# A change to a kernel

A Trainium2 kernel in raw Bass. Each change is traced through the code before it is run; then its result is given, and at the end why.

## The inputs

From the reference program:

~~~python
kernel_name = 'mk_xattn_seq_d2_seqx_r4_4c130d'
~~~

The reference program's inputs, by name, type and shape:

~~~text
x: float32 [4, 512, 512]
ctx_2048: float32 [4, 512, 512]
L0_xattn_ln1_w: float32 [512]
L0_xattn_ln1_b: float32 [512]
L0_xattn_ln2_w: float32 [512]
L0_xattn_ln2_b: float32 [512]
L0_xattn_maa_x: float32 [512]
L0_xattn_maa_w1: float32 [512, 160]
L0_xattn_maa_w2: float32 [5, 32, 512]
L0_xattn_maa_stack: float32 [5, 512]
L0_xattn_time_decay: float32 [512]
L0_xattn_decay_w1: float32 [512, 64]
L0_xattn_decay_w2: float32 [64, 512]
L0_xattn_faaaa: float32 [32, 16]
L0_xattn_Wr: float32 [512, 512]
L0_xattn_Wk: float32 [512, 512]
L0_xattn_Wv: float32 [512, 512]
L0_xattn_Wg: float32 [512, 512]
L0_xattn_Wo: float32 [512, 512]
L0_xattn_gn_w: float32 [512]
L0_xattn_gn_b: float32 [512]
L0_xattn_ffn_maa_k: float32 [512]
L0_xattn_ffn_maa_r: float32 [512]
L0_xattn_ffn_Wk: float32 [512, 512]
L0_xattn_ffn_Wr: float32 [512, 512]
L0_xattn_ffn_Wv: float32 [512, 512]
L1_xattn_ln1_w: float32 [512]
L1_xattn_ln1_b: float32 [512]
L1_xattn_ln2_w: float32 [512]
L1_xattn_ln2_b: float32 [512]
L1_xattn_maa_x: float32 [512]
L1_xattn_maa_w: float32 [512]
L1_xattn_maa_k: float32 [512]
L1_xattn_maa_v: float32 [512]
L1_xattn_maa_r: float32 [512]
L1_xattn_maa_g: float32 [512]
L1_xattn_maa_w1: float32 [512, 160]
L1_xattn_maa_w2: float32 [5, 32, 512]
L1_xattn_time_decay: float32 [512]
L1_xattn_decay_w1: float32 [512, 64]
L1_xattn_decay_w2: float32 [64, 512]
L1_xattn_faaaa: float32 [32, 16, 1]
L1_xattn_Wr: float32 [512, 512]
L1_xattn_Wk: float32 [512, 512]
L1_xattn_Wv: float32 [512, 512]
L1_xattn_Wg: float32 [512, 512]
L1_xattn_Wo: float32 [512, 512]
L1_xattn_gn_w: float32 [512]
L1_xattn_gn_b: float32 [512]
L1_xattn_fmaa_k: float32 [512]
L1_xattn_fmaa_r: float32 [512]
L1_xattn_fWk: float32 [512, 512]
L1_xattn_fWr: float32 [512, 512]
L1_xattn_fWv: float32 [512, 512]
~~~

## The kernel

This version passes the check below. Parts that the changes do not touch are left out, as marked.

~~~python
import numpy as np
import concourse.bass as bass
from concourse import mybir
from contextlib import ExitStack
F32 = mybir.dt.float32
ALU = mybir.AluOpType
ACT = mybir.ActivationFunctionType
P = 128
LAYERS, B, T, C = 2, 4, 512, 512
H, S = 32, 16
CT, TT = C // P, T // P
DM, DD, NF = 32, 64, 5
EPS = 1e-5
VG = 4
Q = P // VG
GROUPS = S // VG
SLOTS = 3
NGROUP = CT * GROUPS
BW, BK, BR, BV, BG = range(NF)
# ... lines 20 to 22 left out
GNW, GNB, LN2W, LN2B, FMK, FMR = range(6)
NVF = 6
WK, WR, WV, WG = range(4)
WO, FK, FR, FV = range(4)
FSLOT = {WO: 0, FK: 1, FR: 0, FV: 1}
# ... lines 28 to 45 stand in the diff
    def __init__(self, sem, per, primed=0):
        self.sem, self.per, self.primed = sem, per, primed
    def at(self, it, n):
        return it * self.per + (n + self.primed)
def build(nc, x, weights_a, weights_f, maa_w1, maa_w2, decay_w1, decay_w2, vectors_a, vectors_f, prev, s0, consts, out):
    ctx = ExitStack()
    with ctx:
        def sb(name, shape):
            return ctx.enter_context(nc.sbuf_tensor(name, shape, F32))
        def flag(name, per=1, primed=0):
            return Flag(ctx.enter_context(nc.semaphore(name)), per, primed)
        wa = sb("wa", [P, 4, CT, C])
        wf = sb("wf", [P, 2, CT, C])
# ... lines 59 to 66 left out
        pv = sb("pv", [P, B, 2, CT])
        st0 = sb("st0", [P, B, CT, S])
        xres = sb("xres", [P, TT, C])
        xa = sb("xa", [P, CT, T + 1])
        sx = sb("sx", [P, CT, T])
        ya = sb("ya", [P, CT, T + 1])
        gate = sb("gate", [P, CT, T])
# ... lines 74 to 76 left out
        kk = sb("kk", [P, CT, T])
        hid = sb("hid", [P, T])
        hid2 = sb("hid2", [P, T])
        kt = sb("kt", [P, 2, T])
        rt = sb("rt", [P, 2, T])
        vt = sb("vt", [P, 2, T])
        wt = sb("wt", [P, 2, T])
        ring = sb("ring", [P, SLOTS, VG, T])
# ... lines 85 to 92 left out
        power = sb("power", [P, TT])
        rstd = sb("rstd", [P, 2, TT])
        eps = sb("eps", [P, 1])
        srow = sb("srow", [P, CT, S])
        xn = mix_k
        xxx = mix_k
        mix_w = ring[:, 2]
        mix_r = xa[:, :, 1:]
        mix_g = sx
        MIXED = {BW: mix_w, BV: mix_v, BK: mix_k, BR: mix_r, BG: mix_g}
        yg = ya[:, :, 1:]
        sig = mix_v
# ... lines 105 to 111 stand in the diff
        py = [ctx.enter_context(nc.psum_tensor(f"py{i}", [P, 512], F32)) for i in range(2)]
        pbonus = ctx.enter_context(nc.psum_tensor("pbonus", [P, 512], F32))
        pvar = ctx.enter_context(nc.psum_tensor("pvar", [P, 512], F32))
        side = [py[0], pbonus]
        full = [flag(f"work_full{b}", PER_BANK[b], primed=1) for b in range(WORK)]
        side_full = [flag(f"side_full{b}", len(SIDE) // 2) for b in range(2)]
        consts_in = flag("consts_in")
        gates_passed = flag("gates_passed")
        power_ready = flag("power_ready")
        zeros_ready = flag("zeros_ready")
# ... lines 122 to 128 stand in the diff
        xn_in = flag("xn_in", 16)
        xres_in = flag("xres_in", 16, primed=16)
        stats_done = [flag(f"stats_done{i}", TT) for i in range(2)]
        moments_done = [flag(f"moments_done{i}", TT) for i in range(2)]
        vareps_ready = [flag(f"vareps_ready{i}") for i in range(2)]
        rstd_done = [flag(f"rstd_done{i}") for i in range(2)]
        normed_ready = [flag(f"normed_ready{i}", TT) for i in range(2)]
# ... lines 136 to 146 left out
        k_ready = flag("k_ready", CT)
        r_ready = flag("r_ready", CT)
        v_ready = flag("v_ready", CT)
        rk_ready = flag("rk_ready", CT)
        bonus_sum = flag("bonus_sum", CT)
        uv_ready = flag("uv_ready", CT)
# ... lines 153 to 156 left out
        rs_ready = flag("rs_ready", NGROUP * 3)
        reduced = flag("reduced", NGROUP)
# ... lines 159 to 164 left out
        yn_ready = flag("yn_ready", CT)
        affine_done = flag("affine_done", CT)
        gate_ready = flag("gate_ready", CT, primed=1)
        yz_done = flag("yz_done", CT)
# ... lines 169 to 176 stand in the diff
        rr_ready = flag("rr_ready", TT)
# ... lines 178 to 183 stand in the diff
            ahead = CT if c == 0 else 0
            LEFT["w", c] = exp_done, ahead + c + 1
            LEFT["k", c] = k_ready, ahead + c + 1
            LEFT["r", c] = r_ready, ahead + c + 1
# ... lines 188 to 194 stand in the diff
            LEFT["fr", t] = rr_ready, t + 1
            LEFT["fv", t] = gated_done, t + 1
        for i, job in enumerate(MIXES):
            LEFT[job] = mterm_done, i + 1
        LEFT["maa_hidden",] = hid_ready, 1
        LEFT["hidden2",] = hid2_ready, 1
        out_t = out.rearrange("b (i p) c -> b p i c", p=P)
        x_t = x.rearrange("b (i p) c -> b p i c", p=P)
        def bank(it, job):
            return work[START[job] if it is None else BANK[job]]
        def side_bank(job):
            return side[SIDE_BANK[job]]
        def pass_gate(engine):
            engine.sem_inc(gates_passed.sem, 1)
        def take(engine, it, job):
            if it is None:
                engine.wait_ge(full[START[job]].sem, 1)
            else:
                engine.wait_ge(full[BANK[job]].sem, full[BANK[job]].at(it, TURN[job] + 1))
# ... lines 214 to 222 left out
        def _(sp):
            def load_attention(layer):
                layers = bass.ds(layer % LAYERS, 1)
                sp.dma_start(va[:], vectors_a[layers][0]).then_inc(small_in.sem, 16)
                sp.dma_start(mw1[:], maa_w1[layers][0]).then_inc(small_in.sem, 16)
                sp.dma_start(mw2[:], maa_w2[layers][0]).then_inc(small_in.sem, 16)
                sp.dma_start(dw1[:], decay_w1[layers][0]).then_inc(small_in.sem, 16)
                sp.dma_start(dw2[:], decay_w2[layers][0]).then_inc(small_in.sem, 16)
                for i in (WV, WK, WR, WG):
                    sp.dma_start(wa[:, i], weights_a[layers][0, :, i]).then_inc(weights_a_in.sem, 16)
            def load_f(layer, which):
                slot = FSLOT[which]
                sp.dma_start(wf[:, slot], weights_f[bass.ds(layer, 1)][0, :, which]).then_inc(slot_in[slot].sem, 16)
# ... lines 236 to 241 stand in the diff
                sp.dma_start(vf[:], vectors_f[bass.ds(layer, 1)][0]).then_inc(vectors_f_in.sem, 16)
                with sp.Fori(0, B) as b:
                    it = layer * B + b
                    before = (it + (LAYERS * B - 1)) // B % LAYERS
# ... lines 246 to 259 stand in the diff
                            load_f(layer, WO)
                        if j >= SLOTS:
                            sp.wait_ge(reduced.sem, reduced.at(it, j - SLOTS + 1))
                        for i in range(VG):
                            sp.dma_start(ring[:, j % SLOTS, i], spread(c, VG * q + i)).then_inc(vb_in[j % SLOTS].sem, 16)
                    take(sp, it, ("fv", TT - 1))
                    pass_gate(sp)
                    load_f(layer, FK)
                sp.wait_ge(gate_ready.sem, gate_ready.at(layer * B + (B - 1), CT))
                pass_gate(sp)
# ... lines 270 to 282 stand in the diff
            for b in range(B - 1):
                act.dma_start(out[b], x[b]).then_inc(home.sem, 16)
            act.wait_ge(consts_in.sem, 3 * 16)
            act.wait_ge(power_ready.sem, 2)
            def leave(it, job, dst, func, done, **kw):
                take(act, it, job)
                nc.scalar.activation(dst, bank(it, job)[:], func, **kw).then_inc(done.sem, 1)
            def leave_w(it, of, c):
                leave(it, ("w", c), wt[:, c % 2], ACT.Exp, exp_done, bias=va[:, TDECAY, c:c + 1])
                act.wait_ge(exp_done.sem, exp_done.at(of, c + 1))
                nc.scalar.activation(wt[:, c % 2], wt[:, c % 2], ACT.Exp, scale=-1.0).then_inc(w_ready.sem, 1)
            def leave_tile(it, name, c, dst, done):
                leave(it, (name, c), dst[:, c % 2], ACT.Identity, done)
            def leave_gate(it, c):
                leave(it, ("g", c), gate[:, c], ACT.Identity, gate_ready)
            def sigmoid(it, lo, hi):
                act.wait_ge(gate_ready.sem, gate_ready.at(it, hi))
                nc.scalar.activation(sig[:, lo:hi], gate[:, lo:hi], ACT.Sigmoid).then_inc(sig_ready.sem, 1)
            def receptance(it):
                for t in range(TT):
# ... lines 303 to 310 stand in the diff
                if c > 0:
                    act.wait_ge(var_ready.sem, var_ready.at(it, c))
                nc.scalar.activation(sq[:], py[c % 2][:], ACT.Identity).then_inc(raw_ready.sem, 1)
            def square(it, c):
                act.wait_ge(centred.sem, centred.at(it, c + 1))
                nc.scalar.activation(sq[:], py[c % 2][:], ACT.Square).then_inc(sq_ready.sem, 1)
            def deviation(it, c):
                act.wait_ge(var_ready.sem, var_ready.at(it, c + 1))
                if c > 0:
                    act.wait_ge(yz_done.sem, yz_done.at(it, c))
                nc.scalar.activation(yn[:], pvar[:], ACT.Ln, bias=eps[:, 0:1]).then_inc(yln_done.sem, 1)
                act.wait_ge(yln_done.sem, yln_done.at(it, c + 1))
                nc.scalar.activation(yn[:], yn[:], ACT.Exp, scale=-0.5).then_inc(ystd_done.sem, 1)
            def affine(it, c):
                act.wait_ge(yn_ready.sem, yn_ready.at(it, c + 1))
                nc.scalar.activation(yn[:], yn[:], ACT.Identity, scale=vf[:, GNW, c:c + 1],
                                     bias=vf[:, GNB, c:c + 1]).then_inc(affine_done.sem, 1)
# ... lines 328 to 330 left out
            def attention_tiles(of, row):
                act.wait_ge(small_in.sem, small_in.at(of // B, 5 * 16))
                nc.scalar.copy(xa[:, :, 0], row).then_inc(prev_ready[0].sem, 1)
                for c in range(CT):
                    take_side(act, of, ("xa", c))
                    normed_tile(xa, c, side_bank(("xa", c)), xa_ready, va, LN1W, LN1B)
            def hidden(of):
                take_side(act, of, ("maa_hidden",))
                nc.scalar.activation(hid[:], side_bank(("maa_hidden",))[:], ACT.Tanh).then_inc(hid_ready.sem, 1)
            def hidden2(of):
                take_side(act, of, ("hidden2",))
                nc.scalar.activation(hid2[0:DD + DM], side_bank(("hidden2",))[0:DD + DM, :], ACT.Tanh).then_inc(hid2_ready.sem, 1)
            attention_tiles(0, pv[:, 0, 1])
            hidden(0)
            hidden2(0)
            leave_w(None, 0, 0)
            leave_tile(None, "v", 0, vt, v_ready)
            leave_tile(None, "k", 0, kt, k_ready)
            leave_tile(None, "r", 0, rt, r_ready)
            act.wait_ge(home.sem, 16 * (B - 1))
            with act.Fori(0, LAYERS) as layer:
                with act.Fori(0, B) as b:
# ... lines 353 to 412 stand in the diff
            act.wait_ge(xn_in.sem, 16 * (1 + LAYERS * B))
        @block.gpsimd
        def _(pool):
            nc.gpsimd.memset(power[:], -0.5).then_inc(power_ready.sem, 1)
# ... lines 417 to 422 left out
            with pool.Fori(0, LAYERS * B) as it:
                root(it + 1, 0)
                root(it, 1)
        @block.vector
        def _(dve):
# ... lines 428 to 433 stand in the diff
                dve.wait_ge(stats_done[half].sem, stats_done[half].at(it, TT))
                pass_gate(dve)
                for t in range(TT):
                    nc.vector.bn_aggr(mv[:, half, t], stats[:, half, t]).then_inc(moments_done[half].sem, 1)
                dve.wait_ge(moments_done[half].sem, moments_done[half].at(it, TT))
                nc.vector.tensor_scalar(vareps[:, half], mv[:, half, :, 1], EPS, None, ALU.add).then_inc(vareps_ready[half].sem, 1)
            def normalise(it, half, src, dst):
                dve.wait_ge(rstd_done[half].sem, rstd_done[half].at(it, 1))
                for t in range(TT):
                    nc.vector.tensor_scalar(dst[:, t], src[:, t], mv[:, half, t, 0:1], rstd[:, half, t:t + 1],
                                            ALU.subtract, ALU.mult).then_inc(normed_ready[half].sem, 1)
# ... lines 445 to 462 left out
            def mix_add(of, i):
                f, c = MIX_ORDER[i]
                dve.wait_ge(mterm_done.sem, mterm_done.at(of, i + 1))
                nc.vector.tensor_tensor(MIXED[f][:, c], scratch[i % 2], xa[:, c, 1:], ALU.add).then_inc(mix_ready.sem, 1)
            def mix(of, lo, hi):
                for i in range(lo, hi):
                    mix_term(of, i, i - 1)
                    if i > lo:
                        mix_add(of, i - 1)
                mix_add(of, hi - 1)
            def mix_pair(of, c):
                i = MIX_ORDER.index((BR, c))
                mix_term(of, i, i)
                mix_term(of, i + 1, i)
                dve.wait_ge(mterm_done.sem, mterm_done.at(of, i + 2))
                mix_add(of, i + 1)
                mix_add(of, i)
            def ynorm(it, c):
                dve.wait_ge(ystd_done.sem, ystd_done.at(it, c + 1))
                nc.vector.tensor_tensor(yn[:], py[c % 2][:], yn[:], ALU.mult).then_inc(yn_ready.sem, 1)
            def ygate(it, c):
                dve.wait_ge(affine_done.sem, affine_done.at(it, c + 1))
                dve.wait_ge(gate_ready.sem, gate_ready.at(it, c + 1))
                nc.vector.tensor_tensor(yg[:, c], yn[:], gate[:, c], ALU.mult).then_inc(yz_done.sem, 1)
# ... lines 487 to 490 left out
            def group(it, j):
# ... lines 492 to 500 left out
                if j > 0:
                    dve.wait_ge(rs_ready.sem, rs_ready.at(it, 3 * j))
# ... lines 503 to 507 left out
                for i in range(2):
                    dve.wait_ge(scan_done.sem, scan_done.at(it, VG * j + 2 * i + 2))
                    nc.vector.tensor_tensor(ring[:, s, 2 * i:2 * i + 2, 1:], states[:, 2 * i:2 * i + 2, 0:T - 1],
                                            rt[:, h:h + 1, 1:].broadcast_to([P, 2, T - 1]),
                                            ALU.mult).then_inc(rs_ready.sem, 1)
                nc.vector.tensor_scalar(ring[:, s, :, 0], srow[:, c, VG * q:VG * q + VG], rt[:, h, 0:1], None,
                                        ALU.mult).then_inc(rs_ready.sem, 1)
# ... lines 515 to 524 left out
            def statistics(of):
                dve.wait_ge(xn_in.sem, xn_in.at(of, 16))
                for t in range(TT):
                    nc.vector.bn_stats(stats[:, 0, t], xn[:, t]).then_inc(stats_done[0].sem, 1)
                moments(of, 0)
            def shift_attention(of):
                dve.wait_ge(small_in.sem, small_in.at(of // B, 5 * 16))
                dve.wait_ge(xa_ready.sem, xa_ready.at(of, CT))
                shift_and_blend(of, 0, xa, sx, xa_ready, xxx, va, MAAX, xxx_ready)
# ... lines 534 to 539 left out
            with dve.Fori(0, LAYERS) as layer:
# ... lines 541 to 543 left out
                with dve.Fori(0, B) as b:
                    it = layer * B + b
                    dve.wait_ge(s0_ready.sem, s0_ready.at(it, 1))
                    for c in range(CT):
                        dve.wait_ge(k_ready.sem, k_ready.at(it, c + 1))
                        dve.wait_ge(r_ready.sem, r_ready.at(it, c + 1))
                        dve.wait_ge(v_ready.sem, v_ready.at(it, c + 1))
                        nc.vector.tensor_tensor(rk[:], rt[:, c % 2], kt[:, c % 2], ALU.mult).then_inc(rk_ready.sem, 1)
                        group(it, GROUPS * c)
                        dve.wait_ge(bonus_sum.sem, bonus_sum.at(it, c + 1))
                        if c > 0:
                            dve.wait_ge(centred.sem, centred.at(it, c))
                        nc.vector.tensor_tensor(uv[:], pbonus[:], vt[:, c % 2], ALU.mult).then_inc(uv_ready.sem, 1)
                        if c == CT - 1:
# ... lines 558 to 587 stand in the diff
                            take(dve, it, ("wo", t))
                            nc.vector.tensor_tensor(xres[:, t], bank(it, ("wo", t))[:], xres[:, t], ALU.add).then_inc(xatt_ready.sem, 1)
                        if t > 0:
# ... lines 591 to 604 stand in the diff
            for t in range(TT):
                dve.wait_ge(last_fv.sem, t + 1)
                gated(None, t, work[t])
        @block.tensor
        def _(pe):
            pe.wait_ge(consts_in.sem, 3 * 16)
            pe.wait_ge(zeros_ready.sem, 1)
            def enter(it, job):
                if it is None:
                    return
                if TURN[job] > 0:
                    done, n = LEFT[JOBS[JOBS.index(job) - WORK]]
                    pe.wait_ge(done.sem, done.at(it, n))
                else:
                    done, n = LEFT[[j for j in JOBS if BANK[j] == BANK[job]][-1]]
                    pe.wait_ge(done.sem, done.at(it, n - done.per))
# ... lines 621 to 625 left out
            def filled(ins, it, job):
                ins.then_inc(full[START[job] if it is None else BANK[job]].sem, 1)
            def filled_side(ins, job):
                ins.then_inc(side_full[SIDE_BANK[job]].sem, 1)
            def project(it, job, weight, src, column):
                enter(it, job)
                for i in range(CT):
                    ins = nc.tensor.matmul(bank(it, job)[:], weight[:, i, column:column + P], src[:, i],
                                           start=i == 0, stop=i == CT - 1)
                filled(ins, it, job)
            def project_tokens(it, job, weight, src, t, tiles=range(CT)):
                if tiles[0] == 0:
                    enter(it, job)
                for i in tiles:
                    ins = nc.tensor.matmul(bank(it, job)[:], src[:, i, P * t:P * (t + 1)], weight[:, i],
                                           start=i == 0, stop=i == CT - 1)
                if tiles[-1] == CT - 1:
                    filled(ins, it, job)
            def receptance(it, t):
                pe.wait_ge(xr2_ready.sem, xr2_ready.at(it, 0))
# ... lines 646 to 657 stand in the diff
                pe.wait_ge(yg_ready.sem, yg_ready.at(it, n))
                for t in range(TT):
                    project_tokens(it, ("wo", t), wf[:, FSLOT[WO]], yg, t, tiles)
            def turn_attention(of):
                for c in range(CT):
                    enter_side(of, ("xa", c))
                    for t in range(TT):
                        if c == 0:
                            pe.wait_ge(normed_ready[0].sem, normed_ready[0].at(of, t + 1))
                        ins = nc.tensor.transpose(side_bank(("xa", c))[:, P * t:P * (t + 1)], xn[:, t, P * c:P * (c + 1)], cst[:, IDENT])
                    filled_side(ins, ("xa", c))
            def turn_ffn(it):
                for t in range(TT):
                    pe.wait_ge(normed_ready[1].sem, normed_ready[1].at(it, t + 1))
                    for c in range(CT):
                        if t == 0:
                            enter(it, ("xc", c))
                        ins = nc.tensor.transpose(bank(it, ("xc", c))[:, P * t:P * (t + 1)], normed[:, t, P * c:P * (c + 1)], cst[:, IDENT])
                        if t == TT - 1:
                            filled(ins, it, ("xc", c))
            def hidden(of):
                job = ("maa_hidden",)
                pe.wait_ge(small_in.sem, small_in.at(of // B, 5 * 16))
                enter_side(of, job)
                for i in range(CT):
                    pe.wait_ge(xxx_ready.sem, xxx_ready.at(of, i + 1))
                    ins = nc.tensor.matmul(side_bank(job)[:], mw1[:, i, 0:P], xxx[:, i], start=i == 0, stop=i == CT - 1)
                filled_side(ins, job)
            def mixes(of, lo, hi):
                for i in range(lo, hi):
                    f, c = MIX_ORDER[i]
                    enter_side(of, MIXES[i])
                    if f == BG:
                        pe.wait_ge(hid2_ready.sem, hid2_ready.at(of, 1))
                    else:
                        pe.wait_ge(hid_ready.sem, hid_ready.at(of, 1))
                    filled_side(nc.tensor.matmul(side_bank(MIXES[i])[:], mw2[:, f, P * c:P * (c + 1)],
                                                 (hid2 if f == BG else hid)[:], start=True, stop=True), MIXES[i])
            def hidden2(of):
# ... lines 697 to 699 left out
                for i in range(CT):
                    for j, (weight, column, src) in enumerate(((dw1, 0, mix_w), (dw1, Q, mix_w), (mw1, P, xxx))):
                        ins = nc.tensor.matmul(side_bank(job)[Q * j:Q * (j + 1), :], weight[:, i, column:column + Q], src[:, i],
# ... lines 703 to 708 left out
            def project_tile(it, of, name, c):
                which, f, n = {"v": (WV, BV, 2 * CT), "k": (WK, BK, 3 * CT), "r": (WR, BR, NF * CT), "g": (WG, BG, NF * CT)}[name]
                pe.wait_ge(weights_a_in.sem, weights_a_in.at(of // B, 4 * 16))
                pe.wait_ge(mix_ready.sem, mix_ready.at(of, n))
                project(it, (name, c), wa[:, which], MIXED[f], P * c)
            def reduce(it, j):
                c, q = j // GROUPS, j % GROUPS
                if q == 0 and c >= 2:
                    pe.wait_ge(yn_ready.sem, yn_ready.at(it, c - 1))
                pe.wait_ge(rs_ready.sem, rs_ready.at(it, 3 * (j + 1)))
                for i in range(VG):
                    ins = nc.tensor.matmul(py[c % 2][Q * i:Q * (i + 1), :], cst[:, REDUCE, Q * q:Q * (q + 1)], ring[:, j % SLOTS, i],
                                           start=q == 0, stop=q == GROUPS - 1)
                ins.then_inc(reduced.sem, 1)
            def centre(it, c):
                pe.wait_ge(raw_ready.sem, raw_ready.at(it, c + 1))
                pe.wait_ge(uv_ready.sem, uv_ready.at(it, c + 1))
                nc.tensor.matmul(py[c % 2][:], cst[:, CENTRE], uv[:], start=True, stop=False)
                nc.tensor.matmul(py[c % 2][:], cst[:, CENTRE], sq[:], start=False, stop=True).then_inc(centred.sem, 1)
# ... lines 728 to 732 left out
            def recurrence_bonus(it, c):
                pe.wait_ge(rk_ready.sem, rk_ready.at(it, c + 1))
                if c > 0:
                    pe.wait_ge(uv_ready.sem, uv_ready.at(it, c))
# ... lines 737 to 745 stand in the diff
            project_tile(None, 0, "r", 0)
            with pe.Fori(0, LAYERS) as layer:
                pe.wait_ge(bonus_ready.sem, layer * CT + CT)
                pass_gate(pe)
                with pe.Fori(0, B) as b:
                    it = layer * B + b
                    recurrence_bonus(it, 0)
                    project_w(it, it, 1)
                    project_tile(it, it, "v", 1)
                    reduce(it, 0)
# ... lines 756 to 773 stand in the diff
                    project_tile(it, it, "g", 0)
                    reduce(it, 6)
                    project_tile(it, it, "g", 1)
                    reduce(it, 7)
                    recurrence_bonus(it, 2)
                    project_w(it, it, 3)
                    centre(it, 1)
                    project_tile(it, it, "v", 3)
                    reduce(it, 8)
                    variance(it, 1)
                    project_tile(it, it, "k", 3)
                    reduce(it, 9)
                    project_tile(it, it, "r", 3)
                    project_tile(it, it, "g", 2)
                    reduce(it, 10)
                    ffn_value(it, 0)
                    ffn_value(it, 1)
                    reduce(it, 11)
                    recurrence_bonus(it, 3)
                    centre(it, 2)
                    ffn_value(it, 2)
# ... lines 795 to 830 stand in the diff
            pe.wait_ge(yn_ready.sem, yn_ready.at(end, 0))
            pe.wait_ge(mterm_done.sem, mterm_done.at(end, NF * CT))
            pe.wait_ge(yln_done.sem, yln_done.at(end, 0))
            pe.wait_ge(xr2_ready.sem, xr2_ready.at(end, 0))
            pe.wait_ge(slot_in[FSLOT[FR]].sem, slot_in[FSLOT[FR]].at(end, 16))
            for t in range(TT):
# ... lines 837 to 843 stand in the diff
                for i in range(CT):
                    ins = nc.tensor.matmul(work[t][:], kk[:, i, P * t:P * (t + 1)], wf[:, FSLOT[FV], i], start=i == 0, stop=i == CT - 1)
                ins.then_inc(last_fv.sem, 1)
def program(nc):
    shapes = {
        "x": [B, T, C], "weights_a": [LAYERS, P, 4, CT, C], "weights_f": [LAYERS, P, 4, CT, C],
        "maa_w1": [LAYERS, P, CT, NF * DM], "maa_w2": [LAYERS, P, NF, C], "decay_w1": [LAYERS, P, CT, DD],
        "decay_w2": [LAYERS, P, C], "vectors_a": [LAYERS, P, NVA, CT], "vectors_f": [LAYERS, P, NVF, CT],
        "prev": [P, B, 2, CT], "s0": [P, B, CT, S], "consts": [P, NCONST, P],
# ... lines 853 to 928 left out
~~~

## The check

Each version is built for the chip and then run in the instruction-level simulator with its race detector on. The run must end, and the outputs must be finite and agree with the reference within bounds. A version can fail by a data race, a semaphore race, a deadlock, NaN or inf, wrong values, a read of memory that it has not written, or a refusal by the build. The simulator fills memory that was never written with NaN and refuses most reads of bytes that still belong to an earlier tile.

## Change 1, to the kernel above

~~~diff
--- before.py
+++ after.py
@@ -28,18 +28,19 @@
 IDENT, HMEAN, CENTRE, HONES, REDUCE = range(5)
 NCONST = 5
 WORK = 4
-JOBS = [("w", 1), ("v", 1), ("k", 1), ("r", 1), ("fr", 0), ("fr", 1), ("fr", 2), ("fr", 3)]
+JOBS = [("w", 1), ("v", 1), ("k", 1), ("r", 1), ("fk", 2), ("fk", 3)] + [("fr", t) for t in range(TT)]
 JOBS += [("w", 2), ("v", 2), ("k", 2), ("r", 2), ("g", 0), ("g", 1)]
 JOBS += [("w", 3), ("v", 3), ("k", 3), ("r", 3), ("g", 2), ("fv", 0), ("fv", 1), ("fv", 2), ("fv", 3), ("g", 3)]
-JOBS += [("wo", t) for t in range(TT)] + [("xc", c) for c in range(CT)]
-JOBS += [("w", 0), ("v", 0), ("fk", 0), ("fk", 1), ("fk", 2), ("fk", 3), ("k", 0), ("r", 0)]
+JOBS += [("wo", t) for t in range(TT)] + [("w", 0), ("v", 0)] + [("xc", c) for c in range(CT)]
+JOBS += [("k", 0), ("fk", 0), ("fk", 1), ("r", 0)]
+FK_ORDER = [2, 3, 0, 1]
 BANK = {job: i % WORK for i, job in enumerate(JOBS)}
 TURN = {job: i // WORK for i, job in enumerate(JOBS)}
 PER_BANK = [sum(BANK[j] == b for j in JOBS) for b in range(WORK)]
 START = {("w", 0): 0, ("v", 0): 1, ("k", 0): 2, ("r", 0): 3}
 MIX_ORDER = [(f, c) for f in (BW, BV, BK) for c in range(CT)] + [(f, c) for c in range(CT) for f in (BR, BG)]
 MIXES = [("mix",) + fc for fc in MIX_ORDER]
-SIDE = [("xa", c) for c in range(CT)] + [("maa_hidden",)] + MIXES[:6] + [("hidden2",)] + MIXES[6:]
+SIDE = [("xa", c) for c in range(CT)] + [("maa_hidden",)] + MIXES[:2 * CT] + [("hidden2",)] + MIXES[2 * CT:]
 SIDE_BANK = {job: i % 2 for i, job in enumerate(SIDE)}
 SIDE_TURN = {job: i // 2 for i, job in enumerate(SIDE)}
 class Flag:
@@ -105,7 +106,7 @@
         normed = ring[:, 1]
         xc = ya
         sxc = states
-        xk2 = ring[:, 0]
+        xk2 = gate
         rr = xr2
         scratch = [rk[:], rt[:, 0]]
         work = [ctx.enter_context(nc.psum_tensor(f"work{i}", [P, 512], F32)) for i in range(WORK)]
@@ -122,7 +123,7 @@
         small_in = flag("small_in", 5 * 16)
         weights_a_in = flag("weights_a_in", 4 * 16)
         vectors_f_in = flag("vectors_f_in")
-        slot_in = [flag(f"wf_in{i}", 2 * 16) for i in range(2)]
+        slot_in = [flag(f"wf_in{i}", 2 * 16, primed=16 * i) for i in range(2)]
         batch_done = flag("batch_done", TT)
         bonus_ready = flag("bonus_ready")
         home = flag("home", 16)
@@ -169,8 +170,8 @@
         sig_ready = flag("sig_ready", 2)
         yg_ready = flag("yg_ready", 3)
         xatt_ready = flag("xatt_ready", TT, primed=1)
-        xc_ready = flag("xc_ready", CT)
-        xk2_ready = flag("xk2_ready", CT)
+        xc_ready = flag("xc_ready", CT, primed=1)
+        xk2_ready = flag("xk2_ready", CT, primed=1)
         xr2_ready = flag("xr2_ready", CT, primed=1)
         relu_done = flag("relu_done", CT, primed=CT)
         kk_ready = flag("kk_ready", CT, primed=1)
@@ -178,6 +179,7 @@
         gated_done = flag("gated_done", TT)
         last = [py[0], py[1], pbonus, pvar]
         last_fr = flag("last_fr", TT)
+        last_fk = flag("last_fk", 2)
         last_fv = flag("last_fv", TT)
         LEFT = {}
         for c in range(CT):
@@ -188,7 +190,7 @@
             LEFT["v", c] = v_ready, ahead + c + 1
             LEFT["g", c] = gate_ready, c + 1
             LEFT["xc", c] = xc_ready, c + 1
-            LEFT["fk", c] = relu_done, c + 1
+            LEFT["fk", c] = relu_done, FK_ORDER.index(c) + 1
             LEFT["xa", c] = xa_ready, c + 1
         for t in range(TT):
             LEFT["wo", t] = xatt_ready, t + 1
@@ -236,6 +238,7 @@
             for tile, src in ((cst, consts), (pv, prev), (st0, s0)):
                 sp.dma_start(tile[:], src).then_inc(consts_in.sem, 16)
             load_attention(0)
+            load_f(0, FK)
             with sp.Fori(0, LAYERS) as layer:
                 sp.wait_ge(xr2_ready.sem, xr2_ready.at(layer * B, 0))
                 pass_gate(sp)
@@ -246,14 +249,18 @@
                     sp.wait_ge(xatt_ready.sem, xatt_ready.at(it, 0))
                     pass_gate(sp)
                     load_f(before, FR)
-                    sp.wait_ge(relu_done.sem, relu_done.at(it, 0))
-                    pass_gate(sp)
-                    load_f(before, FV)
                     for j in range(NGROUP):
                         c, q = j // GROUPS, j % GROUPS
                         if q == 0:
                             sp.wait_ge(v_ready.sem, v_ready.at(it, c + 1))
                             pass_gate(sp)
+                        if j == 1:
+                            sp.wait_ge(xc_ready.sem, xc_ready.at(it, 0))
+                            pass_gate(sp)
+                        if j == GROUPS:
+                            sp.wait_ge(relu_done.sem, relu_done.at(it, 2))
+                            pass_gate(sp)
+                            load_f(before, FV)
                         if j == 2 * GROUPS + 1:
                             take(sp, it, ("fr", TT - 1))
                             pass_gate(sp)
@@ -270,13 +277,14 @@
                 load_attention(layer + 1)
             sp.wait_ge(xatt_ready.sem, xatt_ready.at(LAYERS * B, 0))
             load_f(LAYERS - 1, FR)
-            sp.wait_ge(relu_done.sem, relu_done.at(LAYERS * B, 0))
+            sp.wait_ge(relu_done.sem, relu_done.at(LAYERS * B, 2))
             load_f(LAYERS - 1, FV)
             sp.wait_ge(weights_a_in.sem, weights_a_in.at(LAYERS, 4 * 16))
             sp.wait_ge(small_in.sem, small_in.at(LAYERS, 5 * 16))
         @block.scalar
         def _(act):
             nc.scalar.nop().then_inc(gate_ready.sem, 1)
+            nc.scalar.nop().then_inc(xc_ready.sem, 1)
             nc.scalar.nop().then_inc(relu_done.sem, CT)
             act.dma_start(xn[:], x_t[0]).then_inc(xn_in.sem, 16)
             act.dma_start(xres[:], x_t[B - 1]).then_inc(xres_in.sem, 16)
@@ -303,8 +311,13 @@
                     nc.scalar.activation(rr[:, t], (work[BANK["fr", t]] if it is not None else last[t])[:],
                                          ACT.Sigmoid).then_inc(rr_ready.sem, 1)
             def ffn_key(it, c):
-                leave(it, ("fk", c), kk[:, c], ACT.Relu, relu_done)
-                act.wait_ge(relu_done.sem, relu_done.at(it, c + 1))
+                if it is None:
+                    it = LAYERS * B
+                    act.wait_ge(last_fk.sem, c - 1)
+                    nc.scalar.activation(kk[:, c], work[c - 2][:], ACT.Relu).then_inc(relu_done.sem, 1)
+                else:
+                    leave(it, ("fk", c), kk[:, c], ACT.Relu, relu_done)
+                act.wait_ge(relu_done.sem, relu_done.at(it, FK_ORDER.index(c) + 1))
                 nc.scalar.activation(kk[:, c], kk[:, c], ACT.Square).then_inc(kk_ready.sem, 1)
             def raw(it, c):
                 act.wait_ge(reduced.sem, reduced.at(it, GROUPS * (c + 1)))
@@ -353,60 +366,69 @@
                     it = layer * B + b
                     nc.scalar.copy(srow[:], st0[:, bass.ds(b, 1)][:, 0]).then_inc(s0_ready.sem, 1)
                     act.wait_ge(vectors_f_in.sem, layer * 16 + 16)
-                    for c in range(CT - 1):
-                        if c > 0:
-                            raw(it, c - 1)
-                            act.wait_ge(rs_ready.sem, rs_ready.at(it, 3 * GROUPS * c))
-                        leave_w(it, it, c + 1)
-                        if c > 0:
-                            square(it, c - 1)
-                        leave_tile(it, "v", c + 1, vt, v_ready)
-                        if c > 0:
-                            deviation(it, c - 1)
-                        leave_tile(it, "k", c + 1, kt, k_ready)
-                        if c > 0:
-                            affine(it, c - 1)
-                        leave_tile(it, "r", c + 1, rt, r_ready)
-                        if c == 0:
-                            take(act, it, ("fr", TT - 1))
-                            receptance(it)
-                        elif c == 1:
-                            leave_gate(it, 0)
-                            leave_gate(it, 1)
-                        else:
-                            leave_gate(it, 2)
-                    raw(it, CT - 2)
+                    leave_w(it, it, 1)
+                    leave_tile(it, "v", 1, vt, v_ready)
+                    leave_tile(it, "k", 1, kt, k_ready)
+                    ffn_key(it, 2)
+                    leave_tile(it, "r", 1, rt, r_ready)
+                    ffn_key(it, 3)
+                    raw(it, 0)
+                    take(act, it, ("fr", TT - 1))
+                    receptance(it)
+                    square(it, 0)
+                    act.wait_ge(rs_ready.sem, rs_ready.at(it, 3 * GROUPS))
+                    leave_w(it, it, 2)
+                    deviation(it, 0)
+                    leave_tile(it, "v", 2, vt, v_ready)
+                    leave_tile(it, "k", 2, kt, k_ready)
+                    affine(it, 0)
+                    leave_tile(it, "r", 2, rt, r_ready)
+                    leave_gate(it, 0)
+                    leave_gate(it, 1)
+                    raw(it, 1)
+                    act.wait_ge(rs_ready.sem, rs_ready.at(it, 3 * 2 * GROUPS))
+                    leave_w(it, it, 3)
+                    square(it, 1)
+                    leave_tile(it, "v", 3, vt, v_ready)
+                    deviation(it, 1)
+                    leave_tile(it, "k", 3, kt, k_ready)
                     act.dma_start(xn[:], out_t[bass.ds((b + 1) % B, 1)][0]).then_inc(xn_in.sem, 16)
-                    square(it, CT - 2)
+                    affine(it, 1)
+                    leave_tile(it, "r", 3, rt, r_ready)
+                    leave_gate(it, 2)
+                    raw(it, 2)
+                    square(it, 2)
                     sigmoid(it, 0, CT - 1)
-                    deviation(it, CT - 2)
-                    affine(it, CT - 2)
+                    deviation(it, 2)
+                    affine(it, 2)
                     leave_gate(it, CT - 1)
                     sigmoid(it, CT - 1, CT)
+                    attention_tiles(it + 1, pv[:, bass.ds((b + 1) % B, 1)][:, 0, 1])
                     act.wait_ge(batch_done.sem, batch_done.at(it, TT))
                     act.dma_start(out_t[bass.ds((b + (B - 1)) % B, 1)][0], xres[:]).then_inc(home.sem, 16)
+                    hidden(it + 1)
+                    raw(it, CT - 1)
+                    square(it, CT - 1)
                     act.wait_ge(home.sem, home.at(it, 16 * B))
                     act.dma_start(xres[:], out_t[bass.ds(b, 1)][0]).then_inc(xres_in.sem, 16)
-                    attention_tiles(it + 1, pv[:, bass.ds((b + 1) % B, 1)][:, 0, 1])
-                    raw(it, CT - 1)
-                    square(it, CT - 1)
-                    hidden(it + 1)
                     deviation(it, CT - 1)
                     affine(it, CT - 1)
                     hidden2(it + 1)
+                    leave_w(it, it + 1, 0)
+                    leave_tile(it, "v", 0, vt, v_ready)
                     take(act, it, ("xc", 0))
                     nc.scalar.copy(xc[:, :, 0], pv[:, bass.ds(b, 1)][:, 0, 0]).then_inc(prev_ready[1].sem, 1)
                     for c in range(CT):
                         take(act, it, ("xc", c))
                         normed_tile(xc, c, bank(it, ("xc", c)), xc_ready, vf, LN2W, LN2B)
-                    leave_w(it, it + 1, 0)
-                    leave_tile(it, "v", 0, vt, v_ready)
-                    for c in range(CT):
-                        ffn_key(it, c)
                     leave_tile(it, "k", 0, kt, k_ready)
+                    ffn_key(it, 0)
+                    ffn_key(it, 1)
                     leave_tile(it, "r", 0, rt, r_ready)
             act.wait_ge(last_fr.sem, TT)
             receptance(None)
+            ffn_key(None, 2)
+            ffn_key(None, 3)
             act.wait_ge(batch_done.sem, batch_done.at(LAYERS * B, TT))
             act.dma_start(out_t[B - 1], xres[:]).then_inc(home.sem, 16)
             act.wait_ge(home.sem, 16 * (B - 1 + LAYERS * B + 1))
@@ -428,6 +450,7 @@
             nc.vector.memset(xr2[:], 0.0).then_inc(xr2_ready.sem, 1)
             nc.vector.memset(kk[:], 0.0).then_inc(kk_ready.sem, 1)
             nc.vector.memset(hid2[DD + DM:], 0.0).then_inc(zeros_ready.sem, 1)
+            nc.vector.memset(gate[:], 0.0).then_inc(xk2_ready.sem, 1)
             nc.vector.nop().then_inc(xatt_ready.sem, 1)
             dve.wait_ge(consts_in.sem, 3 * 16)
             def moments(it, half):
@@ -558,30 +581,30 @@
                             gated(it, 0, bank(it, ("fv", 0)))
                             gated(it, 1, bank(it, ("fv", 1)))
                             ysilu(it, 0, CT - 2)
+                            statistics(it + 1)
                         group(it, GROUPS * c + 1)
                         if c > 0:
                             ynorm(it, c - 1)
                         if c == CT - 1:
+                            normalise(it + 1, 0, xn, xn)
                             gated(it, 2, bank(it, ("fv", 2)))
                             gated(it, 3, bank(it, ("fv", 3)))
-                            statistics(it + 1)
                         group(it, GROUPS * c + 2)
                         if c == CT - 1:
                             ygate(it, c - 1)
                             ysilu(it, CT - 2, CT - 1)
-                            normalise(it + 1, 0, xn, xn)
+                            dve.wait_ge(gate_ready.sem, gate_ready.at(it, CT))
+                            shift_attention(it + 1)
                         group(it, GROUPS * c + 3)
                         if 0 < c < CT - 1:
                             ygate(it, c - 1)
-                    dve.wait_ge(gate_ready.sem, gate_ready.at(it, CT))
-                    shift_attention(it + 1)
                     dve.wait_ge(reduced.sem, reduced.at(it, NGROUP - 1))
-                    mix(it + 1, 0, 1)
+                    mix(it + 1, 0, CT + 1)
                     ynorm(it, CT - 1)
-                    mix(it + 1, 1, 2)
+                    mix(it + 1, CT + 1, CT + 2)
                     ygate(it, CT - 1)
                     ysilu(it, CT - 1, CT)
-                    mix(it + 1, 2, CT)
+                    mix(it + 1, CT + 2, 2 * CT)
                     dve.wait_ge(xres_in.sem, xres_in.at(it, 16))
                     for t in range(TT + 1):
                         if t < TT:
@@ -591,14 +614,13 @@
                             dve.wait_ge(xatt_ready.sem, xatt_ready.at(it, t))
                             nc.vector.bn_stats(stats[:, 1, t - 1], xres[:, t - 1]).then_inc(stats_done[1].sem, 1)
                     moments(it, 1)
-                    mix(it + 1, CT, CT + 2)
+                    mix(it + 1, 2 * CT, 2 * CT + 2)
                     normalise(it, 1, xres, normed)
-                    mix(it + 1, CT + 2, 2 * CT + 2)
+                    mix(it + 1, 2 * CT + 2, 3 * CT)
+                    mix_pair(it + 1, 0)
                     dve.wait_ge(vectors_f_in.sem, layer * 16 + 16)
-                    dve.wait_ge(reduced.sem, reduced.at(it, NGROUP))
                     shift_and_blend(it, 1, xc, sxc, xc_ready, xk2, vf, FMK, xk2_ready)
-                    mix(it + 1, 2 * CT + 2, 3 * CT)
-                    for c in range(CT):
+                    for c in range(1, CT):
                         mix_pair(it + 1, c)
                     for c in range(CT):
                         blend(xr2, xc, sxc, c, vf[:, FMR, c:c + 1], xr2_ready)
@@ -646,12 +668,13 @@
                 pe.wait_ge(slot_in[FSLOT[FR]].sem, slot_in[FSLOT[FR]].at(it, 16))
                 project_tokens(it, ("fr", t), wf[:, FSLOT[FR]], xr2, t)
             def ffn_value(it, t):
-                pe.wait_ge(kk_ready.sem, kk_ready.at(it, 0))
+                pe.wait_ge(kk_ready.sem, kk_ready.at(it, 2))
                 pe.wait_ge(slot_in[FSLOT[FV]].sem, slot_in[FSLOT[FV]].at(it, 16))
                 project_tokens(it, ("fv", t), wf[:, FSLOT[FV]], kk, t)
             def ffn_key(it, c):
-                pe.wait_ge(xk2_ready.sem, xk2_ready.at(it, CT))
-                pe.wait_ge(slot_in[FSLOT[FK]].sem, slot_in[FSLOT[FK]].at(it, 32))
+                ahead = c < 2
+                pe.wait_ge(xk2_ready.sem, xk2_ready.at(it, CT if ahead else 0))
+                pe.wait_ge(slot_in[FSLOT[FK]].sem, slot_in[FSLOT[FK]].at(it, 32 if ahead else 0))
                 project(it, ("fk", c), wf[:, FSLOT[FK]], xk2, P * c)
             def output(it, tiles, n):
                 pe.wait_ge(slot_in[FSLOT[WO]].sem, slot_in[FSLOT[WO]].at(it, 32))
@@ -737,9 +760,9 @@
                 nc.tensor.matmul(pbonus[:], bonus[:, c], rk[:], start=True, stop=True).then_inc(bonus_sum.sem, 1)
             turn_attention(0)
             hidden(0)
-            mixes(0, 0, CT + 2)
+            mixes(0, 0, 2 * CT)
             hidden2(0)
-            mixes(0, CT + 2, NF * CT)
+            mixes(0, 2 * CT, NF * CT)
             project_w(None, 0, 0)
             project_tile(None, 0, "v", 0)
             project_tile(None, 0, "k", 0)
@@ -756,18 +779,20 @@
                     project_tile(it, it, "k", 1)
                     reduce(it, 1)
                     project_tile(it, it, "r", 1)
+                    ffn_key(it, 2)
+                    reduce(it, 2)
+                    ffn_key(it, 3)
                     receptance(it, 0)
-                    reduce(it, 2)
+                    reduce(it, 3)
                     receptance(it, 1)
+                    recurrence_bonus(it, 1)
                     receptance(it, 2)
-                    reduce(it, 3)
                     receptance(it, 3)
-                    recurrence_bonus(it, 1)
+                    centre(it, 0)
                     project_w(it, it, 2)
-                    centre(it, 0)
-                    project_tile(it, it, "v", 2)
                     reduce(it, 4)
                     variance(it, 0)
+                    project_tile(it, it, "v", 2)
                     project_tile(it, it, "k", 2)
                     reduce(it, 5)
                     project_tile(it, it, "r", 2)
@@ -795,36 +820,33 @@
                     reduce(it, 12)
                     variance(it, 2)
                     ffn_value(it, 3)
+                    project_tile(it, it, "g", 3)
                     reduce(it, 13)
-                    project_tile(it, it, "g", 3)
+                    pe.wait_ge(yn_ready.sem, yn_ready.at(it, CT - 1))
+                    pe.wait_ge(uv_ready.sem, uv_ready.at(it, CT))
+                    turn_attention(it + 1)
                     output(it, range(CT - 2), 1)
                     reduce(it, 14)
                     output(it, range(CT - 2, CT - 1), 2)
-                    pe.wait_ge(yn_ready.sem, yn_ready.at(it, CT - 1))
-                    pe.wait_ge(uv_ready.sem, uv_ready.at(it, CT))
-                    turn_attention(it + 1)
+                    hidden(it + 1)
                     reduce(it, 15)
+                    mixes(it + 1, 0, 2)
                     centre(it, 3)
-                    hidden(it + 1)
+                    mixes(it + 1, 2, CT)
                     variance(it, 3)
-                    mixes(it + 1, 0, CT)
+                    mixes(it + 1, CT, 2 * CT)
                     output(it, range(CT - 1, CT), 3)
-                    mixes(it + 1, CT, CT + 2)
                     hidden2(it + 1)
-                    mixes(it + 1, CT + 2, 2 * CT)
-                    turn_ffn(it)
                     mixes(it + 1, 2 * CT, 2 * CT + 2)
                     project_w(it, it + 1, 0)
                     project_tile(it, it + 1, "v", 0)
+                    turn_ffn(it)
+                    mixes(it + 1, 2 * CT + 2, 3 * CT + 2)
+                    project_tile(it, it + 1, "k", 0)
+                    mixes(it + 1, 3 * CT + 2, 3 * CT + 4)
                     ffn_key(it, 0)
-                    mixes(it + 1, 2 * CT + 2, 3 * CT)
+                    mixes(it + 1, 3 * CT + 4, 3 * CT + 6)
                     ffn_key(it, 1)
-                    mixes(it + 1, 3 * CT, 3 * CT + 2)
-                    ffn_key(it, 2)
-                    mixes(it + 1, 3 * CT + 2, 3 * CT + 4)
-                    ffn_key(it, 3)
-                    mixes(it + 1, 3 * CT + 4, 3 * CT + 6)
-                    project_tile(it, it + 1, "k", 0)
                     mixes(it + 1, 3 * CT + 6, NF * CT)
                     project_tile(it, it + 1, "r", 0)
             end = LAYERS * B
@@ -837,7 +859,14 @@
                 for i in range(CT):
                     ins = nc.tensor.matmul(last[t][:], xr2[:, i, P * t:P * (t + 1)], wf[:, FSLOT[FR], i], start=i == 0, stop=i == CT - 1)
                 ins.then_inc(last_fr.sem, 1)
-            pe.wait_ge(kk_ready.sem, kk_ready.at(end, 0))
+            pe.wait_ge(xk2_ready.sem, xk2_ready.at(end, 0))
+            pe.wait_ge(slot_in[FSLOT[FK]].sem, slot_in[FSLOT[FK]].at(end, 0))
+            for c in (2, 3):
+                enter(end, JOBS[c - 2])
+                for i in range(CT):
+                    ins = nc.tensor.matmul(work[c - 2][:], wf[:, FSLOT[FK], i, P * c:P * (c + 1)], xk2[:, i], start=i == 0, stop=i == CT - 1)
+                ins.then_inc(last_fk.sem, 1)
+            pe.wait_ge(kk_ready.sem, kk_ready.at(end, 2))
             pe.wait_ge(slot_in[FSLOT[FV]].sem, slot_in[FSLOT[FV]].at(end, 16))
             for t in range(TT):
                 enter(end, JOBS[t])
~~~

### Trace

**Step 1, hunks in order.**
- `JOBS` is reordered: fk 2/3 move to the front, w0/v0 before xc, k0 before fk0/fk1. `FK_ORDER` is new. `SIDE` puts `hidden2` after eight mixes.
- `xk2` moves from `ring[:, 0]` to `gate`.
- `slot_in[1]` is primed 16; `xc_ready` and `xk2_ready` are primed 1; `last_fk` is new; `LEFT["fk"]` follows `FK_ORDER`.
- SP: initial `load_f(0, FK)`, a wait on `xc_ready` at j=1, the FV load moved to j=4, and a changed tail.
- ACT: an `xc_ready` nop, `ffn_key(None, c)`, an unrolled batch body, an earlier `xn` DMA, earlier `attention_tiles`.
- DVE: a gate memset; statistics, normalise and shift moved earlier; mixes regrouped; the wait on `reduced` NGROUP removed.
- PE: fk 2/3 at the next batch, `turn_attention` before `reduce(it, 14)`, new tail order, epilogue fk 2/3.

**Step 2, work banks.** The list still has 40 jobs, ten per bank. Indices: w1 v1 k1 r1 = 0–3, fk2 fk3 = 4, 5, fr = 6–9, w2 v2 k2 r2 g0 g1 = 10–15, w3 v3 k3 r3 g2 = 16–20, fv = 21–24, g3 = 25, wo = 26–29, w0 v0 = 30, 31, xc = 32–35, k0 fk0 fk1 r0 = 36–39. PE issues r1, fk2, fk3, fr0…fr3, w2…, g3, wo, w0, v0, xc, k0, fk0, fk1, r0. That is the same order, so every `TURN + 1` count meets its own fill. ACT reads fk2 before r1, but these are banks 0 and 3 with separate semaphores.

**Step 3, first-trip entries.** Bank 1 now ends with fk0: `LEFT` is `relu_done, 3`, so v1 waits for `at(0, -1)` = 0 + (-1 + 4) = 3, which the priming of 4 already meets. Does v1 overwrite the START v0? PE issues w1 first, and that waits `k_ready >= 1`. ACT left v0 before k0 on its FIFO queue, so v0 is out. k1 enters bank 2 (wait of 4, primed), whose START k0 is covered by the same `k_ready`. r1 waits `r_ready >= 1`. On a later trip it=1, v1 waits 7: priming 4, fk2 5, fk3 6, fk0 7. That is the right reader.

**Step 4, weight slot 1.** `at(it, n)` = 32·it + n + 16. Initial FK reaches 16, FV 32, FK 48. At it=0 fk2/fk3 wait for 16, `ffn_value` for 32, fk0/fk1 for 48; at it=1 fk2 waits for 48 again. FV is issued only after `relu_done.at(it, 2)`, so both late keys have left and their wait has passed. FK is issued after `take(sp, it, ("fv", TT - 1))`. No two loads share an unresolved count.

**Step 5, `xk2` in `gate`.** At it=0, fk2 reads the memset zeros through `xk2_ready.at(0, 0)` = 1, so the result is finite. In a middle trip `shift_and_blend` overwrites gate after the last `ygate` and `ysilu`; ACT's sigmoid reads precede `sig_ready`. The next writer is `leave_gate(it, 0)`, which takes g0, issued on PE after fk3. The Trainium skill's page on the tensor engine says matmuls complete in program order, so both fk reads are finished.

**Step 6, the ring.** Slot 0 no longer holds `xk2`, which accounts for the removed `reduced` wait. SP's j=0 load follows `xatt_ready.at(it, 0)`, hence the wo fills, hence reduce 15. Slot 1 holds `normed`; j=1 waits `xc_ready.at(it, 0)` = 4·it + 1, all four tiles of the previous batch read after the transposes. Slot 2 holds `mix_w`, written after `reduced` NGROUP-1, which is reduce 14, the last use of slot 2.

**Step 7, `xn`/`xxx`/`mix_k`.** The DMA into `xn` is issued after `leave_tile(it, "k", 3, ...)`, whose take proves the last projection from `mix_k` done. Its DRAM source, batch b+1, was stored at it-2 and `home` was waited there; at it=0 and it=1, `home` 48 covers it. Statistics wait for `xn_in`. `xxx` overwrites `xn` after `xa_ready` CT, past all transposes. Does BK mix 8 overwrite `xxx` before `hidden2` reads it? Its addend comes from the PE mix 8, issued after `hidden2`, and `mterm_done` carries that order.

**Step 8, side banks.** `hidden2` is index 13 and PE issues mixes 0–7, `hidden2`, 8–19: matching. 26 jobs leave 13 per bank. `turn_attention` writes `py[0]` and `pbonus` only after `yn_ready` 3 and `uv_ready` 4, which are their last readers. No conflict with c=3, which uses `py[1]`.

**Step 9, can the early turn deadlock?** PE after reduce 13 needs `ynorm(it, 2)` and the normalised `xn`; DVE does both after group 13, before group 14. ACT reaches `attention_tiles` after g3, already issued by PE. At a layer end ACT needs the next `small_in`; SP needs reduce 12, fv3 and `gate_ready` CT, all earlier. DVE's shift needs xa only. wo0, wo1, wo2 need fv1–fv3 left, done by `gated`; wo3 needs g3 left. No cycle.

**Step 10, tail of the batch.** DVE mixes 0–4 need PE mixes 2–4; PE reaches them through centre 3 and variance 3, which ask only ACT. `ynorm(it, 3)` then needs variance 3. PE mix 7 needs mterm 5's count 6, made by the mix before `ygate`. The output tile 3 follows. `mix_v` columns 0 and 1 are overwritten before the last `ysilu`, which uses sig column 3 only; columns 2 and 3 come after it.
`xc2` and `xc3` enter once w0 and v0 left, and ACT leaves those first. fk0 waits `xk2_ready`; DVE reaches that blend after mixes 10–13, all issued before k0 and fk0. Mixes 14 and 15 need pair 0 only.

**Step 11, start of the batch.** PE bonus 1 needs rk 1, after k1, r1, v1 left. Centre 0 needs `raw(it, 0)`, placed before ACT's take of fr3. ACT waits for rs 12 before overwriting the c=0 halves, and rs 24 before the c=1 halves. `deviation(it, 0)` needs variance 0, reachable after reduce 4; no later tile from ACT is required for that group.

**Step 12, values and epilogue.** `kk_ready.at(it, 2)` = 4·it + 3: memset 1, then two late keys at it=0. At the end 1 + 32 + 2 = 35, as waited. `relu_done` ends the loop at 36; epilogue ACT waits 37 and 38. `last_fk` thresholds are 1 and 2. PE enters work 0 with `k_ready` 33 and work 1 with 35. The final fv matmuls follow both squares, so banks 0 and 1 are read. FV loads after 38.

**Step 13, unseen lines.** `shift_and_blend`, `mix_term`, `enter_side` and `ysilu` are not printed; whether they address the newly primed flags with `.at` rests outside the printed lines.

**Step 14, forecast.** No printed line yields a race, a cycle or a stale value. The riskiest new access is fk2/fk3 reading `gate` in the next batch; PE order before g0 closes it against `leave_gate`. The version is expected to pass, with residual doubt in the omitted helpers.

Verdict before the run: it passes the check (chance of passing: 86 in 100).

### Result

The version passed the check.

## Why change 1 passed

A near version failed with a data race:

~~~text
RaceCondition: Single-core race (core 0)
WRITE(ring) without proper synchronization with prior op READ(ring) which is PE instruction #304, but this WRITE is only synchronized with PE instructions through #303. The current op is SDMA packets on HWDGE queue of SP (qSPDynamicHW) engines 0,1,2,3,4,5,6,7 (#87 on engine 0).
Prior Instruction I-2425 :  PE Matmult wait:S[xatt_ready]>=R[PE_tmp_1944] out=[dt.float32@work0_set:[[512, 128], [1, 128]]] in=[dt.float32@cst_set:[[640, 128], [1, 128]], dt.float32@ring_set+2048:[[6144, 128], [1, 128]]] start_tensor_calc=True stop_tensor_calc=True is_transpose=True tile_size=(128, 128) tile_position=(0, 0) 
[cut]
~~~

From that version to this one:

~~~diff
--- before.py
+++ after.py
@@ -171,5 +171,5 @@
         yg_ready = flag("yg_ready", 3)
         xatt_ready = flag("xatt_ready", TT, primed=1)
-        xc_ready = flag("xc_ready", CT)
+        xc_ready = flag("xc_ready", CT, primed=1)
         xk2_ready = flag("xk2_ready", CT, primed=1)
         xr2_ready = flag("xr2_ready", CT, primed=1)
@@ -255,4 +255,7 @@
                             sp.wait_ge(v_ready.sem, v_ready.at(it, c + 1))
                             pass_gate(sp)
+                        if j == 1:
+                            sp.wait_ge(xc_ready.sem, xc_ready.at(it, 0))
+                            pass_gate(sp)
                         if j == GROUPS:
                             sp.wait_ge(relu_done.sem, relu_done.at(it, 2))
@@ -282,4 +285,5 @@
         def _(act):
             nc.scalar.nop().then_inc(gate_ready.sem, 1)
+            nc.scalar.nop().then_inc(xc_ready.sem, 1)
             nc.scalar.nop().then_inc(relu_done.sem, CT)
             act.dma_start(xn[:], x_t[0]).then_inc(xn_in.sem, 16)
~~~

The easiest break is ring slot 1, which is also `normed = ring[:, 1]`, read by the transposes in `turn_ffn`. In the kernel before the change, `relu_done.at(it, 0)` stood before the whole ring loop, and both w0/v0 and the keys came after `turn_ffn` on PE, so either `relu_done` or `v_ready` proved the transposes finished. The change moves `project_tile(it, it + 1, "v", 0)` ahead of `turn_ffn(it)` and moves the `relu_done` wait to `j == GROUPS`. `v_ready` then proves nothing about the transposes.

The line that keeps slot 1 right is `sp.wait_ge(xc_ready.sem, xc_ready.at(it, 0))` at `j == 1`. Its value is 4·it + 1: the nop meets it for the first batch, and afterwards it means all four xc tiles were read from PSUM, hence every transpose is complete.

The near version lacks that wait, the priming and the nop. Its message names a transpose from `ring_set` into `work0` waiting on `xatt_ready`. That matches xc 0, job 32 in bank 0, whose entry waits for wo 2. The SP ring write reached PE only through #303, one instruction short of this reader, #304. The message prints the read at `ring_set+2048` with a row of 6144 elements; a slot is 4·512 = 2048 elements, so the read starts slot 1, which is `normed`. It does not print j; the first load into slot 1 is j=1. The deciding rule, that a write must be ordered after earlier reads, comes from the message; the aliasing comes from the code.

The trace in hindsight. Step 6 decided it: "j=1 waits `xc_ready.at(it, 0)` = 4·it + 1" is exactly what the near version lacks. It did not say that v0 now precedes the transposes, which is why `v_ready` no longer suffices.

Step 10 is false in "centre 3 and variance 3, which ask only ACT": `centre` also waits for `uv_ready.at(it, c + 1)`, a DVE increment, value 4·it + 4 here. It is given in the c=3 pass before the mixes, so no cycle follows. Step 9's "DVE's shift needs xa only" is also too narrow: DVE waits there for `gate_ready` and `small_in` as well. ACT leaves g3 and waits for the same `small_in` before it makes the xa tiles, so again no cycle follows. In step 12 the 35 for work 1 is a count of `relu_done`, not of `k_ready`, because bank 1 ends with fk0.

The other recounted values hold: 7, 48, 13, 33, 35, 37, 38. Step 13 rested on left-out helpers, and step 10 on the unprinted body of variance. The pass settles those doubts for the simulator; a chip run is not run.

To carry over. When a change moves a producer's job ahead of reads of a buffer that a DMA refills, recheck whether each flag the DMA waits on still implies those reads are finished, for every alias of the buffer.
